# A change to a kernel

A Trainium2 kernel in raw Bass. Each change is traced through the code before it is run; then its result is given, and at the end why.

## The inputs

From the reference program:

~~~python
kernel_name = 'mk_hybrid_d1_jaxref_r8_de7de4'
~~~

The reference program's inputs, by name, type and shape:

~~~text
L0_attn_a_x: float32 [4, 256, 512]
L0_attn_a_Wq_down: float32 [512, 64]
L0_attn_a_Wq_up: float32 [64, 512]
L0_attn_a_Wq_rope: float32 [512, 8192]
L0_attn_a_Wkv_down: float32 [512, 64]
L0_attn_a_Wk_up: float32 [64, 512]
L0_attn_a_Wv_up: float32 [64, 512]
L0_attn_a_Wk_rope: float32 [512, 64]
L0_attn_a_Wo: float32 [512, 512]
L0_attn_b_in_proj_w: float32 [18560, 512]
L0_attn_b_conv_w: float32 [10240, 1, 4]
L0_attn_b_conv_b: float32 [10240]
L0_attn_b_dt_bias: float32 [128]
L0_attn_b_A_log: float32 [128]
L0_attn_b_D: float32 [128]
L0_attn_b_norm_w: float32 [8192]
L0_attn_b_out_proj_w: float32 [512, 8192]
L0_ffn_lora_A: float32 [8, 16, 512]
L0_ffn_lora_B: float32 [8, 512, 16]
L0_ffn_W: float32 [512, 512]
L0_ffn_bias: float32 [512]
L0_ffn_lora_weights: float32 [8]
~~~

## The kernel

This version passes the check below. Parts that the changes do not touch are left out, as marked.

~~~python
import math
from contextlib import ExitStack
import concourse.bass as bass
from concourse import mybir
ds = bass.ds
F32 = mybir.dt.float32
F16 = mybir.dt.float16
BF16 = mybir.dt.bfloat16
ALU = mybir.AluOpType
ACT = mybir.ActivationFunctionType
AX = mybir.AxisListType
P = 128
TOK = 1024
TT = TOK // P
D = 512
DC = D // P
NB = 4
HALF = 512
PAIRS = 64
GROUPS = 8
GP = PAIRS // GROUPS
NT = 80
GATE_T, HS_T, B_T, C_T, DT_T = 0, PAIRS, 2 * PAIRS, 2 * PAIRS + GROUPS, 2 * PAIRS + 2 * GROUPS
TAPS, BIAS, SKIP = slice(0, 4), 4, 5
INTER = 8192
EPS = 1e-5
XS = 256.0
WS = 256.0
# ... lines 29 to 32 left out
def split_passes(hi_l, lo_l, hi_r, lo_r):
    return ((hi_l, hi_r), (hi_l, lo_r), (lo_l, hi_r))
def alone(eng, held):
    eng.sem_inc(held, 1)
def build(nc, d, out):
    with ExitStack() as ctx:
        def sb(name, shape, dt=F32, c=ctx):
            return c.enter_context(nc.sbuf_tensor(name, shape, dt))
        m = Shared()
        m.x = sb("x_resid", [P, TT, D])
        m.ident = sb("ident", [P, P])
        m.identb = sb("identb", [P, P], BF16)
        m.ones = sb("ones", [P, 1])
        m.eps = sb("eps", [P, 1])
        m.bias = sb("bias_rows", [P, D])
        m.xh = sb("xT_hi", [P, DC, TOK], F16)
        m.xl = sb("xT_lo", [P, DC, TOK], F16)
        m.sem = lambda name: ctx.enter_context(nc.semaphore(name))
        m.held = m.sem("held")
        m.stage_sems = [m.sem("stage_" + n) for n in ("stats", "moments", "sd", "rstd", "recip", "normed", "turned",
                                                      "hi", "taken", "product", "added", "bias_added")]
        m.stage_counts = {s: 2 for s in m.stage_sems}
        m.bank = [ctx.enter_context(nc.psum_tensor(f"bank{i}", [P, 512], F32)) for i in range(8)]
        m.weff_kept = nc.dram_tensor("weff_kept", [2, P, DC, D], F16, kind="Internal").ap()
        m.weff_moved = m.sem("weff_moved")
        m.pair_cut = nc.dram_tensor("pair_cut", [PAIRS, P, 4 * D], F16, kind="Internal").ap()
        m.bc_cut = nc.dram_tensor("bc_cut", [2 * GROUPS + 1, P, 2 * D], F16, kind="Internal").ap()
        m.out_cut = nc.dram_tensor("out_cut", [2, D, INTER], F16, kind="Internal").ap()
        m.cut_stored, m.bc_stored = [m.sem(f"cut_stored{k}") for k in range(2)], m.sem("cut_bc_stored")
        m.pair_landed, m.bc_landed = [m.sem(f"pair_turned_landed{k}") for k in range(2)], m.sem("bc_turned_landed")
        m.rows_landed = m.sem("rows_landed")
        m.dt_proj = m.sem("dt_proj")
        m.chan = sb("chan", [P, NT, 8])
# ... lines 66 to 70 left out
            m.weff = [sb(f"weff_{p}", [P, DC, D], F16, c=early) for p in "hl"]
            m.conv_rows = sb("conv_rows", [NT, P * 4], c=early)
            m.bias_rows = sb("conv_bias_rows", [NT, P], c=early)
            m.skip_rows = sb("skip_rows", [2, PAIRS], c=early)
            m.halves = sb("halves", [2, P], c=early)
            m.dt_w = sb("dt_w", [P, 2 * DC, P], F16, c=early)
            m.halves_set = m.sem("halves_set")
# ... lines 78 to 84 left out
        def sb(name, shape, dt=F32):
            return c.enter_context(nc.sbuf_tensor(name, shape, dt))
        def sem(name):
            return m.sem(name)
        w_raw, weff = sb("w_raw", [P, DC, D]), sb("weff", [P, DC, D])
# ... lines 90 to 97 left out
        lora_ready, added = sem("lora_ready"), sem("lora_added")
# ... lines 99 to 155 left out
            def _(act):
                for c_ in range(DC):
                    act.wait_ge(w_turned, c_ + 1)
                    nc.scalar.activation(weff[:, c_, :], m.bank[1 + c_ % 2][:, :], ACT.Copy
                                         ).then_inc(w_copied, 1)
                for c_ in range(DC):
                    act.wait_ge(added, c_ + 1)
                    nc.scalar.activation(weff_p[0][:, c_, :], weff[:, c_, :], ACT.Copy, scale=WS).then_inc(weff_hi, 1)
# ... lines 164 to 180 left out
def token_stage(nc, m, name, c, split=False, weights=None, bias=None, heads_out=None,
                weights_to=None, weights_from=None, loads=None):
    def sb(n, shape, dt=F32):
        return c.enter_context(nc.sbuf_tensor(f"{name}_{n}", shape, dt))
    stats = sb("stats", [P, TT, 6])
    moments = sb("moments", [P, TT, 2])
    rstd = sb("rstd", [P, TT])
    recip = sb("recip", [P, 2, P]) if heads_out is not None else None
    tile_n = [sb(f"tile{k}", [P, D]) for k in range(2)]
    parts = isinstance(weights, list)
    if parts:
        tile_p = [[sb(f"turned_{p}{k}", [P, DC, P], F16) for p in "hl"] for k in range(2)]
# ... lines 193 to 198 left out
    was = dict(m.stage_counts)
    for s, on, n in ((stats_done, ln, TT), (moments_done, ln, TT), (sd_done, ln, 2), (rstd_done, ln, 2),
                     (recip_done, not ln, TT), (normed, True, TT), (turned, True, TT), (hi_done, split or parts, TT),
                     (taken, True, TT), (product, not split, TT), (added, not split, TT),
                     (bias_added, bias is not None, TT)):
        m.stage_counts[s] += n if on else 0
    with nc.Block() as block:
        @block.sync
        def _(sp):
            if loads is not None:
                loads(sp)
            if weights_to is not None:
                for p in range(2):
                    sp.dma_start(weights_to[p], weights[p][:, :, :]).then_inc(m.weff_moved, 16)
                sp.wait_ge(m.weff_moved, 32)
            if weights_from is not None:
                for p in range(2):
                    sp.dma_start(weights[p][:, :, :], weights_from[p]).then_inc(m.weff_moved, 16)
# ... lines 217 to 285 left out
        def _(pool):
            if bias is not None:
                with pool.Fori(0, TT) as t:
                    pool.wait_ge(normed, was[normed] + t + 1)
                    nc.gpsimd.tensor_tensor(m.x[:, ds(t, 1), :], m.x[:, ds(t, 1), :],
                                            bias[:, :].unsqueeze(1), ALU.add).then_inc(bias_added, 1)
# ... lines 292 to 315 left out
        def _(pe):
            def turn(t, k):
                pe.wait_ge(normed, was[normed] + t + 1)
                pe.wait_ge(taken, was[taken] + t - 1)
                for c_ in range(DC):
                    last = nc.tensor.transpose(m.bank[k][:, c_ * P:(c_ + 1) * P],
                                               tile_n[k][:, c_ * P:(c_ + 1) * P], m.ident[:, :])
                last.then_inc(turned, 1)
            def multiply(t, k):
# ... lines 325 to 328 left out
                if parts:
                    passes = [ab for c_ in range(DC) for ab in split_passes(
                        tile_p[k][0][:, c_, :], tile_p[k][1][:, c_, :], weights[0][:, c_, :], weights[1][:, c_, :])]
                else:
                    passes = [(tile_t[k][:, c_, :], weights[:, c_, :]) for c_ in range(DC)]
# ... lines 334 to 346 left out
def turn_pair(m, sp, n, k):
    sp.dma_start(m.w_pair[k][:, :, :], m.pair_cut[ds(n, 1)].rearrange("a p x -> (a p) x"), transpose=True
                 ).then_inc(m.pair_landed[k], 16)
def turn_bc(m, sp, g):
    for z in range(2):
        sp.dma_start(m.w_bc[:, 2 * DC * z:2 * DC * (z + 1), :],
                     m.bc_cut[ds(g + GROUPS * z, 1)].rearrange("a p x -> (a p) x"), transpose=True
                     ).then_inc(m.bc_landed, 16)
def attention(nc, m, d, c):
    def sb(n, shape, dt=F32):
        return c.enter_context(nc.sbuf_tensor(n, shape, dt))
    def sem(n):
        return m.sem(n)
    Q_R = QS / (XS * WS)
# ... lines 361 to 366 stand in the diff
    q_a = [sb(f"q_a{k}", [P, 2, TOK], F16) for k in range(4)]
    q_b = [sb(f"q_b{k}", [P, 2, TOK], F16) for k in range(4)]
    vals = sb("vals", [P, TT, P, 5])
    wo = sb("wo", [P, DC, D])
    rope_raw = [sb(f"rope_raw{k}", [P, DC, P]) for k in range(2)]
    w_rope = d["L0_attn_a_Wq_rope"].rearrange("(c p) n -> p c n", p=P)
    qc_rows = nc.dram_tensor("qc_rows", [3 * D, TOK], F16, kind="Internal").ap()
    kc_rows = nc.dram_tensor("kc_rows", [3 * D, TOK], F16, kind="Internal").ap()
    out_rows = nc.dram_tensor("out_rows", [PAIRS, P, 512], F32, kind="Internal").ap()
    wo_landed = sem("wo_landed")
    rope_landed = [sem(f"rope_landed{k}") for k in range(2)]
    with ExitStack() as c2:
        def sb2(n, shape, dt=F32):
            return c2.enter_context(nc.sbuf_tensor(n, shape, dt))
# ... lines 381 to 402 left out
        with nc.Block() as block:
# ... lines 404 to 428 left out
            def _(pool):
                for k in range(4):
                    nc.gpsimd.memset(q_b[k][64:128, :, :], 0.0).then_inc(rows_set, 1)
                for k in range(2):
                    nc.gpsimd.memset(key_m[k][64:128, :], 0.0).then_inc(rows_set, 1)
                    nc.gpsimd.memset(key_b[k][64:65, :], MAX_S).then_inc(rows_set, 1)
                pool.wait_ge(rows_set, 8)
                nc.gpsimd.memset(vals[:, :, :, 4:5], 1.0).then_inc(rows_set, 1)
# ... lines 437 to 465 left out
            def _(act):
# ... lines 467 to 472 left out
                for h in range(2):
                    act.wait_ge(lat_ready, h + 3)
                    nc.scalar.activation(key_a[:, h * HALF:(h + 1) * HALF], m.bank[h][:, :], ACT.Copy,
                                         scale=Q_R).then_inc(lat_hi, 1)
# ... lines 477 to 486 left out
            def _(dve):
# ... lines 488 to 493 left out
                for h in range(2):
                    cols = slice(h * HALF, (h + 1) * HALF)
                    dve.wait_ge(lat_hi, h + 1)
                    nc.vector.scalar_tensor_tensor(key_lo[:, cols], m.bank[h][0:64, :], Q_R, key_a[0:64, cols],
                                                   ALU.mult, ALU.subtract).then_inc(lat_lo, 1)
                for n in range(16):
                    w, g, h = n // 8, n % 8 // 2, n % 2
                    cols = slice(h * HALF, (h + 1) * HALF)
                    dve.wait_ge(c_hi, n + 1)
                    nc.vector.scalar_tensor_tensor(content[w][1][:, g, cols], m.bank[4 + n % 4][:, :], QS,
                                                   content[w][0][:, g, cols], ALU.mult, ALU.subtract
                                                   ).then_inc(c_lo, 1)
    out_landed = [sem(f"out_rows_landed{k}") for k in range(2)]
# ... lines 507 to 514 stand in the diff
            for g in groups:
                sp.dma_start(mixed[:, g, :].rearrange("p (h b q) -> p h b q", h=2, b=2)[:, :, b, :],
                             stored[32 * g:32 * g + 32, b, 0:4]).then_inc(landed, 16)
    with ExitStack() as c2:
        def sb2(n, shape, dt=F32):
            return c2.enter_context(nc.sbuf_tensor(n, shape, dt))
        rope = [[sb2(f"rope_{p}{k}", [P, DC, P], F16) for p in "hl"] for k in range(2)]
# ... lines 522 to 552 left out
        def after(eng, s, n):
            if not isinstance(n, int) or n > 0:
                eng.wait_ge(s, n)
        def walk(eng, step):
            step(0, 0)
            with eng.Fori(0, 14) as i:
                for k in range(1, 5):
# ... lines 560 to 565 stand in the diff
                def load_rope(pr, k):
                    after(sp, rope_split, pr - 1)
                    sp.dma_start(rope_raw[k % 2][:, :, :], w_rope[:, :, ds(pr * P, P)]
                                 ).then_inc(rope_landed[k % 2], 16)
                def load_queries(pr, k):
                    after(sp, st_ready, pr * 8 - 24)
                    for e in range(2):
                        at = MAX_ROW + 1 + 12 * e
# ... lines 574 to 596 left out
                def store(pr, k):
                    sp.wait_ge(ot_out, pr + 1)
                    sp.dma_start(out_rows[ds(pr, 1)].rearrange("a p q -> (a p) q"), ot[k % 2][:, :]
                                 ).then_inc(out_landed[k % 2], 16)
                def step(pr, k):
# ... lines 602 to 609 left out
                        move_max(pr + 1, k + 1)
                    if has(pr - 1):
# ... lines 612 to 620 stand in the diff
                for n in range(3):
                    load_queries(n, n)
# ... lines 623 to 631 left out
                move_max(0, 0)
# ... lines 633 to 638 stand in the diff
                    nc.gpsimd.memset(neg_max[k][:, :], 0.0).then_inc(neg_cleared, 1)
                def value_slot(pr, k):
                    after(pool, vals_done, pr * 2 - 2)
                    alone(pool, m.held)
                    nc.gpsimd.tensor_copy(vals_k[k % 2][:, :, :, :].rearrange("p t e v -> p t (e v)"),
                                          vals[:, :, ds(pr * 2, 2), :].rearrange("p t e v -> p t (e v)")
                                          ).then_inc(vslot_ready, 1)
# ... lines 646 to 671 left out
                def step(pr, k):
# ... lines 673 to 703 left out
                    pool.dma_start(m.pair_cut[ds(pr, 1)].rearrange("a p x -> (a p) x"),
                                   pair_p[k % 2].rearrange("p z s n -> p (z s n)")).then_inc(m.cut_stored[k % 2], 16)
# ... lines 706 to 709 left out
                load_bc(8 * GROUPS)
# ... lines 711 to 714 left out
                pool.wait_ge(cut_done, 12)
# ... lines 716 to 721 stand in the diff
                    cols = slice(h * HALF, (h + 1) * HALF)
                    if third == 0:
                        if h == 0:
                            pe.wait_ge(rope_split, pr + 1)
                        after(pe, q_lo, pr * 2 + h - 1)
                    passes = [ab for c_ in range(DC) for ab in split_passes(
                        rope[k % 2][0][:, c_, :], rope[k % 2][1][:, c_, :], m.xh[:, c_, cols], m.xl[:, c_, cols])]
# ... lines 729 to 793 left out
                        scores_for_max(n, n, u)
# ... lines 795 to 800 stand in the diff
                    act.wait_ge(rope_landed[k % 2], (pr - k % 2) * 8 + 16)
                    after(act, proj_done, pr * 2 - 2)
                    nc.scalar.activation(rope[k % 2][0][:, :, :], rope_raw[k % 2][:, :, :], ACT.Copy, scale=WS
                                         ).then_inc(rope_hi, 1)
                def queries(pr, k, h):
# ... lines 806 to 809 left out
                    nc.scalar.activation(q_p[k % 2][0][:, h * HALF:(h + 1) * HALF], proj_bank[h][:, :],
                                         ACT.Copy, scale=Q_R).then_inc(q_hi, 1)
# ... lines 812 to 852 left out
                        cut_rope(n + 2, n + 2)
# ... lines 854 to 859 stand in the diff
                    dve.wait_ge(rope_hi, pr + 1)
                    nc.vector.scalar_tensor_tensor(*[t[:, :, :].rearrange("p c n -> p (c n)") for t in
                                                     (rope[k % 2][1], rope_raw[k % 2])], WS,
                                                   rope[k % 2][0][:, :, :].rearrange("p c n -> p (c n)"),
                                                   ALU.mult, ALU.subtract).then_inc(rope_split, 1)
                def queries(pr, k, h):
                    cols = slice(h * HALF, (h + 1) * HALF)
                    dve.wait_ge(q_hi, pr * 2 + h + 1)
                    nc.vector.scalar_tensor_tensor(q_p[k % 2][1][:, cols], proj_bank[h][:, :], Q_R,
                                                   q_p[k % 2][0][:, cols], ALU.mult, ALU.subtract).then_inc(q_lo, 1)
# ... lines 870 to 874 left out
                def maximum(pr, k, n):
# ... lines 876 to 879 left out
                    nc.vector.tensor_reduce(neg_max[k % 2][:, e * 8 + 2 * b:e * 8 + 2 * b + 2], s_bank[n % 2][:, :]
                                            .rearrange("p (t k) -> p t k", t=2), AX.X, ALU.max,
                                            negate=True).then_inc(max_done, 1)
                def step(pr, k):
# ... lines 884 to 887 left out
                    for n in range(8):
                        if has(pr + 2):
# ... lines 890 to 895 stand in the diff
                cut_rope(1, 1)
# ... lines 897 to 901 left out
                for n in range(2):
# ... lines 903 to 1141 stand in the diff
    def sem(n):
        return m.sem(n)
    OUT_S = 1 / (XS * WS)
    DT_, AC_, DEC_ = 0, 16, 32
    chan = m.chan
    steps = sb("steps", [P, PAIRS, 40])
# ... lines 1148 to 1150 left out
    conv = [sb(f"conv{h}", [P, HALF]) for h in range(2)]
# ... lines 1152 to 1168 left out
    gated_p = [[sb(f"gated_{p}{k}", [P, GP, P], F16) for p in "hl"] for k in range(2)]
# ... lines 1170 to 1177 left out
        sem(n) for n in ("diff_done", "decay_done", "g_done", "y_ready", "off_ready"))
# ... lines 1179 to 1183 left out
    var_ready, sd_done, rstd_done, out_ready, out_added = (
        sem(n) for n in ("var_ready", "sd_done", "ssm_rstd_done", "out_ready", "out_added"))
    rstd_ready, out_scaled, out_hi, out_lo = (
        sem(n) for n in ("rstd_ready", "out_scaled", "out_hi", "out_lo"))
# ... lines 1188 to 1192 left out
     biased) = m.stage_sems
    was = m.stage_counts
    stored = sem("stored")
    weff = [w[:, :, :].rearrange("p (c a) n -> p c (a n)", c=DC) for w in w_pair]
# ... lines 1197 to 1468 left out
            def ffn(t):
                pe.wait_ge(lo_done, was[lo_done] + t + 1)
                if t >= 2:
                    pe.wait_ge(added, was[added] + t - 1)
                passes = [ab for c_ in range(DC) for ab in split_passes(
                    ln_parts[t % 2][0][:, c_, :], ln_parts[t % 2][1][:, c_, :], weff[0][:, c_, :], weff[1][:, c_, :])]
                for i, (x, w) in enumerate(passes):
                    last = nc.tensor.matmul(b_ffn[t % 2][:, :], x, w, start=i == 0, stop=i == len(passes) - 1)
                last.then_inc(product, 1)
# ... lines 1478 to 1632 left out
            def deviation(t):
                act.wait_ge(moments_done, was[moments_done] + t + 1)
                nc.scalar.activation(ln_rstd[:, t:t + 1], ln_moments[:, t, 1:2], ACT.Sqrt, bias=m.eps[:, 0:1]
                                     ).then_inc(ln_sd_done, 1)
# ... lines 1637 to 1795 left out
            def measure(t):
                dve.wait_ge(out_added, (GROUPS - 1) * TT + t + 1 + CREDIT)
                nc.vector.bn_stats(ln_stats[:, t, :], m.x[:, t, :]).then_inc(stats_done, 1)
                dve.wait_ge(stats_done, was[stats_done] + t + 1)
                nc.vector.bn_aggr(ln_moments[:, t, :], ln_stats[:, t, :]).then_inc(moments_done, 1)
            def normalise(t):
                dve.wait_ge(ln_sd_done, was[ln_sd_done] + t + 1)
                nc.vector.reciprocal(ln_rstd[:, t:t + 1], ln_rstd[:, t:t + 1]).then_inc(ln_rstd_done, 1)
                dve.wait_ge(ln_rstd_done, was[ln_rstd_done] + t + 1)
                if t >= 2:
                    dve.wait_ge(turned, was[turned] + t - 1)
                nc.vector.tensor_scalar(ln_tile[t % 2][:, :], m.x[:, t, :], ln_moments[:, t, 0:1],
                                        ln_rstd[:, t:t + 1], ALU.subtract, ALU.mult).then_inc(normed, 1)
# ... lines 1809 to 1814 left out
            def add_ffn(t):
                dve.wait_ge(product, was[product] + t + 1)
                dve.wait_ge(biased, was[biased] + t + 1)
                nc.vector.scalar_tensor_tensor(m.x[:, t, :], b_ffn[t % 2][:, :], OUT_S, m.x[:, t, :],
                                               ALU.mult, ALU.add).then_inc(added, 1)
# ... lines 1820 to 1842 left out
            def weigh(n, k, u):
                h, e = u // 2, u % 2
                pool.wait_ge(decay_done, n * 4 + u + 1)
                pool.wait_ge(y_ready, n * 4 + (2 * h - 2 + CREDIT))
                nc.gpsimd.tensor_tensor(g_t[u][:, :], acum_k[k][:, e, h * HALF:(h + 1) * HALF],
                                        cb_diag[:, 4 * h:4 * h + 4, :].rearrange("p t l -> p (t l)"), ALU.mult
                                        ).then_inc(g_done, 1)
# ... lines 1850 to 1925 left out
~~~

## The check

Each version is built for the chip and then run in the instruction-level simulator with its race detector on. The run must end, and the outputs must be finite and agree with the reference within bounds. A version can fail by a data race, a semaphore race, a deadlock, NaN or inf, wrong values, a read of memory that it has not written, or a refusal by the build. The simulator fills memory that was never written with NaN and refuses most reads of bytes that still belong to an earlier tile.

## Change 1, to the kernel above

~~~diff
--- before.py
+++ after.py
@@ -361,6 +361,7 @@
     EXP_SCALE = 1.0 / (QS * QS * (4 + 64) ** 0.5)
     MAX_ROW, MAX_S = 64, 32768.0
     ROWS = MAX_ROW + 1 + 24
+    EARLY = PAIRS - 6
     key_a = sb("key_a", [P, TOK], F16)
     key_b = [sb(f"key_b{k}", [P, TOK], F16) for k in range(2)]
     key_m = [sb(f"key_m{k}", [P, TOK], F16) for k in range(2)]
@@ -507,8 +508,16 @@
     mixed = sb("mixed", [P, DC, TOK])
     total = sb("total", [P, TOK])
     early_landed, late_landed = sem("mix_early_landed"), sem("mix_late_landed")
+    stored = out_rows.rearrange("n (e b v) (h q) -> (n e) b v h q", e=2, b=2, h=2)
+    def load_late(sp, sums):
+        for h in range(2):
+            for b in range(2):
+                at = 32 * (2 * h + b)
+                sp.dma_start(sums[at:at + 32, :], stored[96:P, b, 4, h]).then_inc(late_landed, 16)
+        for b in range(2):
+            sp.dma_start(mixed[:, DC - 1, :].rearrange("p (h b q) -> p h b q", h=2, b=2)[:, :, b, :],
+                         stored[96:P, b, 0:4]).then_inc(late_landed, 16)
     def load_mixed(sp, groups, rows, landed):
-        stored = out_rows.rearrange("n (e b v) (h q) -> (n e) b v h q", e=2, b=2, h=2)
         for b in range(2):
             sp.dma_start(total[rows, :].rearrange("p (h b q) -> p h b q", h=2, b=2)[:, :, b, :], stored[rows, b, 4]
                          ).then_inc(landed, 16)
@@ -560,6 +569,8 @@
                     step(i * 4 + k, k % 4)
             for pr in range(57, PAIRS):
                 step(pr, pr % 4)
+        rest = between(nc, m, rope, vals[:, :, :, :].rearrange("p t h v -> p (t h v)"), wo, wo_landed, mixed, total,
+                       out_landed, early_landed, late_landed, load_late, vslot_ready)
         with nc.Block() as block:
             @block.sync
             def _(sp):
@@ -612,9 +623,9 @@
                         store(pr - 1, k + 3)
                     if has(pr + 3):
                         move_queries(pr + 3, k + 3)
-                    if isinstance(pr, int) and pr == PAIRS - 2:
+                    if isinstance(pr, int) and pr == EARLY:
                         for j in range(2):
-                            sp.wait_ge(out_landed[j], 31 * 16 + 1)
+                            sp.wait_ge(out_landed[j], EARLY // 2 * 16 - 15)
                         load_mixed(sp, range(DC - 1), slice(0, 96), early_landed)
                 for k in range(2):
                     sp.sem_inc(out_landed[k], 1)
@@ -633,6 +644,7 @@
                 move_queries(2, 2)
                 walk(sp, step)
                 store(PAIRS - 1, PAIRS - 1)
+                rest.sync(sp)
             @block.gpsimd
             def _(pool):
                 for k in range(2):
@@ -716,6 +728,7 @@
                 store_bc(8 * GROUPS)
                 load_bc(0)
                 walk(pool, step)
+                rest.gpsimd(pool)
             @block.tensor
             def _(pe):
                 def project(pr, k, h, third):
@@ -795,6 +808,10 @@
                 turn_max(0, 0)
                 walk(pe, step)
                 values(PAIRS - 1, PAIRS - 1, 1)
+                pe.wait_ge(q_lo, PAIRS * 2)
+                pe.wait_ge(max_done, PAIRS * 8)
+                pe.wait_ge(neg_out, PAIRS)
+                rest.tensor(pe, st_taken=(exp_done, PAIRS * 8), ot_taken=(ot_out, PAIRS))
             @block.scalar
             def _(act):
                 def cut_rope(pr, k):
@@ -854,6 +871,7 @@
                 take_max(0, 0)
                 walk(act, step)
                 take_outputs(PAIRS - 1, PAIRS - 1)
+                rest.scalar(act)
             @block.vector
             def _(dve):
                 def cut_rope(pr, k):
@@ -890,6 +908,9 @@
                             maximum(pr + 2, k + 2, n)
                         if n == 5 and has(pr + 3):
                             queries(pr + 3, k + 3, 1)
+                    if isinstance(pr, int) and pr == PAIRS - 1:
+                        dve.wait_ge(vslot_ready, PAIRS)
+                        rest.invert_early(dve)
                     low_pair(pr, k)
                 dve.wait_ge(neg_cleared, 2)
                 cut_rope(0, 0)
@@ -903,239 +924,253 @@
                     for u in range(8):
                         maximum(n, n, u)
                 walk(dve, step)
-    between(nc, m, d, wo, wo_landed, mixed, total, out_landed, early_landed, late_landed, load_mixed)
-def between(nc, m, d, wo, wo_landed, mixed, total, out_landed, early_landed, late_landed, load_mixed):
-    with ExitStack() as c:
-        def sb(n, shape, dt=F32):
-            return c.enter_context(nc.sbuf_tensor("bt_" + n, shape, dt))
-        def sem(n):
-            return m.sem("bt_" + n)
-        spread_w = sb("spread_w", [P, P, 4])
-        stats = [sb(f"stats{s}", [P, TT, 6]) for s in range(2)]
-        moments = [sb(f"moments{s}", [P, TT, 2]) for s in range(2)]
-        rstd = [sb(f"rstd{s}", [P, TT]) for s in range(2)]
-        tile_n = [[sb(f"normed{s}{k}", [P, D]) for k in range(2)] for s in range(2)]
-        parts = [[sb(f"turned_{p}{k}", [P, DC, P], F16) for p in "hl"] for k in range(2)]
-        spread_set = sem("spread_set")
-        inverted_late, spread, mixed_done = (sem(n) for n in ("inverted_late", "spread", "mixed"))
-        rows_turned, chan_set = sem("rows_turned"), sem("chan_set")
-        (stats_done, moments_done, sd_done, rstd_done, recip_done, normed, turned, hi_done, lo_done, product, added,
-         biased) = m.stage_sems
-        was = dict(m.stage_counts)
-        for s in m.stage_sems:
-            m.stage_counts[s] += {recip_done: 4, biased: TT}.get(s, 2 * TT)
-        LAG = 2
-        def nth(signal, s, t):
-            before = min(t + 1, TT) + max(0, t - LAG) if s == 0 else min(t + LAG + 1, TT) + t + 1
-            return was[signal] + before
-        wo_bank, ffn_bank = (m.bank[5], m.bank[6]), (m.bank[7], m.bank[2])
-        turn_bank = ((m.bank[3], m.bank[4]), (m.bank[0], m.bank[1]))
-        spread_bank = (*ffn_bank, *turn_bank[1])
-        QUARTER = TOK // 4
-        with nc.Block() as block:
-            @block.sync
-            def _(sp):
-                for k in range(2):
-                    sp.wait_ge(out_landed[k], 32 * 16 + 1)
-                load_mixed(sp, (DC - 1,), slice(96, P), late_landed)
-                for k in range(2):
-                    sp.wait_ge(m.cut_stored[k], 16 * PAIRS)
-                sp.wait_ge(m.bc_stored, 16 * (2 * GROUPS + 1))
-                sp.wait_ge(m.rows_landed, 16 * 5)
-                sp.dma_start(m.dt_w[:, :, :], m.bc_cut[2 * GROUPS], transpose=True).then_inc(m.rows_landed, 16)
-                turn_bc(m, sp, 0)
-                for n in range(2):
-                    turn_pair(m, sp, n, n)
-                for p in range(2):
-                    sp.dma_start(m.weff_kept[p], m.weff[p][:, :, :]).then_inc(m.weff_moved, 16)
-                sp.wait_ge(m.weff_moved, 32)
-            @block.gpsimd
-            def _(pool):
-                for t in range(TT):
-                    pool.wait_ge(normed, nth(normed, 0, t))
-                    nc.gpsimd.tensor_tensor(m.x[:, t, :], m.x[:, t, :], m.bias[:, :], ALU.add).then_inc(biased, 1)
-            @block.tensor
-            def _(pe):
-                def turn_rows():
-                    pe.wait_ge(m.rows_landed, 16 * 5)
-                    pe.wait_ge(m.halves_set, 3)
-                    conv = m.conv_rows[:, :].rearrange("t (p k) -> t k p", k=4)
-                    for k in range(4):
-                        nc.tensor.transpose(wo_bank[0][:, k * NT:(k + 1) * NT], conv[:, k, :],
-                                            m.ident[0:NT, 0:NT])
-                    nc.tensor.transpose(wo_bank[1][:, 0:NT], m.bias_rows[:, :], m.ident[0:NT, 0:NT])
-                    nc.tensor.matmul(wo_bank[1][:, NT:NT + PAIRS], m.halves[:, :], m.skip_rows[:, :],
-                                     start=True, stop=True).then_inc(rows_turned, 1)
-                def spread_group(n, rows):
-                    g, h = n // 2, n % 2
-                    if n >= 4:
-                        pe.wait_ge(mixed_done, n - 3)
-                    nc.tensor.matmul(spread_bank[n % 4][:, :],
-                                     spread_w[rows, 32 * g:32 * g + 32, :].rearrange("p h v -> p (h v)"),
-                                     total[rows, h * HALF:(h + 1) * HALF], start=True, stop=True).then_inc(spread, 1)
-                def out_product(t, groups):
-                    if t >= 2:
-                        pe.wait_ge(added, nth(added, 0, t - 2))
-                    for g in groups:
-                        last = nc.tensor.matmul(wo_bank[t % 2][:, :], mixed[:, g, t * P:(t + 1) * P], wo[:, g, :],
-                                                start=g == 0, stop=g == DC - 1)
-                    if g == DC - 1:
-                        last.then_inc(product, 1)
-                def turn(s, t):
-                    pe.wait_ge(normed, nth(normed, s, t))
-                    if t >= 2:
-                        pe.wait_ge(lo_done, nth(lo_done, s, t - 2))
-                    for c_ in range(DC):
-                        last = nc.tensor.transpose(turn_bank[s][t % 2][:, c_ * P:(c_ + 1) * P],
-                                                   tile_n[s][t % 2][:, c_ * P:(c_ + 1) * P], m.ident[:, :])
-                    last.then_inc(turned, 1)
-                def ffn(t):
-                    pe.wait_ge(lo_done, nth(lo_done, 0, t))
-                    if t >= 2:
-                        pe.wait_ge(added, nth(added, 1, t - 2))
-                    passes = [ab for c_ in range(DC) for ab in split_passes(
-                        parts[t % 2][0][:, c_, :], parts[t % 2][1][:, c_, :], m.weff[0][:, c_, :], m.weff[1][:, c_, :])]
-                    for i, (x, w) in enumerate(passes):
-                        last = nc.tensor.matmul(ffn_bank[t % 2][:, :], x, w, start=i == 0, stop=i == len(passes) - 1)
+                rest.vector(dve)
+def between(nc, m, parts, place, wo, wo_landed, mixed, total, out_landed, early_landed, late_landed, load_late, vslot_ready):
+    used = [0]
+    def view(columns):
+        used[0] += columns
+        return place[:, used[0] - columns:used[0]]
+    def sem(n):
+        return m.sem("bt_" + n)
+    spread_w = view(4 * P).rearrange("p (h v) -> p h v", v=4)
+    stats = [view(TT * 6).rearrange("p (t x) -> p t x", t=TT) for s in range(2)]
+    moments = [view(TT * 2).rearrange("p (t x) -> p t x", t=TT) for s in range(2)]
+    rstd = [view(TT) for s in range(2)]
+    tile_n = [[view(D) for k in range(2)] for s in range(2)]
+    late = view(TOK // 4)
+    spread_set = sem("spread_set")
+    inverted_late, spread, mixed_done = (sem(n) for n in ("inverted_late", "spread", "mixed"))
+    rows_turned, chan_set = sem("rows_turned"), sem("chan_set")
+    (stats_done, moments_done, sd_done, rstd_done, recip_done, normed, turned, hi_done, lo_done, product, added,
+     biased) = m.stage_sems
+    was = dict(m.stage_counts)
+    for s in m.stage_sems:
+        m.stage_counts[s] += {recip_done: 4, biased: TT}.get(s, 2 * TT)
+    LAG = 2
+    def nth(signal, s, t):
+        before = min(t + 1, TT) + max(0, t - LAG) if s == 0 else min(t + LAG + 1, TT) + t + 1
+        return was[signal] + before
+    wo_bank, ffn_bank = (m.bank[5], m.bank[6]), (m.bank[7], m.bank[2])
+    turn_bank = ((m.bank[3], m.bank[4]), (m.bank[0], m.bank[1]))
+    spread_bank = (*ffn_bank, *turn_bank[1])
+    rows_bank = turn_bank[0][0]
+    QUARTER = TOK // 4
+    class Rest:
+        @staticmethod
+        def sync(sp):
+            sp.wait_ge(vslot_ready, PAIRS)
+            for k in range(2):
+                sp.wait_ge(out_landed[k], 32 * 16 + 1)
+            load_late(sp, late)
+            for k in range(2):
+                sp.wait_ge(m.cut_stored[k], 16 * PAIRS)
+            sp.wait_ge(m.bc_stored, 16 * (2 * GROUPS + 1))
+            sp.wait_ge(m.rows_landed, 16 * 5)
+            sp.dma_start(m.dt_w[:, :, :], m.bc_cut[2 * GROUPS], transpose=True).then_inc(m.rows_landed, 16)
+            turn_bc(m, sp, 0)
+            for n in range(2):
+                turn_pair(m, sp, n, n)
+            for p in range(2):
+                sp.dma_start(m.weff_kept[p], m.weff[p][:, :, :]).then_inc(m.weff_moved, 16)
+            sp.wait_ge(m.weff_moved, 32)
+        @staticmethod
+        def gpsimd(pool):
+            for t in range(TT):
+                pool.wait_ge(normed, nth(normed, 0, t))
+                nc.gpsimd.tensor_tensor(m.x[:, t, :], m.x[:, t, :], m.bias[:, :], ALU.add).then_inc(biased, 1)
+        @staticmethod
+        def tensor(pe, st_taken, ot_taken):
+            def turn_rows():
+                pe.wait_ge(m.rows_landed, 16 * 5)
+                pe.wait_ge(m.halves_set, 3)
+                conv = m.conv_rows[:, :].rearrange("t (p k) -> t k p", k=4)
+                for k in range(4):
+                    nc.tensor.transpose(rows_bank[:, k * NT:(k + 1) * NT], conv[:, k, :],
+                                        m.ident[0:NT, 0:NT])
+                nc.tensor.transpose(rows_bank[:, 4 * NT:5 * NT], m.bias_rows[:, :], m.ident[0:NT, 0:NT])
+                nc.tensor.matmul(rows_bank[:, 5 * NT:5 * NT + PAIRS], m.halves[:, :], m.skip_rows[:, :],
+                                 start=True, stop=True).then_inc(rows_turned, 1)
+            def spread_group(n, rows):
+                g, h = n // 2, n % 2
+                if n >= 4:
+                    pe.wait_ge(mixed_done, n - 3)
+                nc.tensor.matmul(spread_bank[n % 4][:, :],
+                                 spread_w[rows, 32 * g:32 * g + 32, :].rearrange("p h v -> p (h v)"),
+                                 total[rows, h * HALF:(h + 1) * HALF], start=True, stop=True).then_inc(spread, 1)
+            def spread_late(h):
+                pe.wait_ge(mixed_done, h + 3)
+                for b in range(2):
+                    rows = slice(32 * (2 * h + b), 32 * (2 * h + b) + 32)
+                    last = nc.tensor.matmul(spread_bank[2 + h][:, b * QUARTER:(b + 1) * QUARTER],
+                                            spread_w[rows, rows, :].rearrange("p h v -> p (h v)"),
+                                            late[rows, :], start=True, stop=True, skip_group_check=True)
+                last.then_inc(spread, 1)
+            def out_product(t, groups):
+                if t >= 2:
+                    pe.wait_ge(added, nth(added, 0, t - 2))
+                for g in groups:
+                    last = nc.tensor.matmul(wo_bank[t % 2][:, :], mixed[:, g, t * P:(t + 1) * P], wo[:, g, :],
+                                            start=g == 0, stop=g == DC - 1)
+                if g == DC - 1:
                     last.then_inc(product, 1)
-                def steps_half(h):
-                    pe.wait_ge(m.rows_landed, 16 * 6)
-                    pe.wait_ge(added, nth(added, 0, TT - 1))
-                    pe.wait_ge(lo_done, nth(lo_done, 1, 4 * h + 3))
-                    cols = slice(h * HALF, (h + 1) * HALF)
-                    passes = [ab for c_ in range(DC) for ab in split_passes(
-                        m.dt_w[:, c_, :], m.dt_w[:, DC + c_, :], m.xh[:, c_, cols], m.xl[:, c_, cols])]
-                    for i, (w, x) in enumerate(passes):
-                        last = nc.tensor.matmul(wo_bank[h][:, :], w, x, start=i == 0, stop=i == len(passes) - 1)
-                    last.then_inc(m.dt_proj, 1)
-                turn_rows()
-                pe.wait_ge(spread_set, 1)
-                pe.wait_ge(recip_done, was[recip_done] + 4)
-                for n in range(4):
-                    spread_group(n, slice(0, 96))
-                for n in range(4, 6):
-                    spread_group(n, slice(0, 96))
-                pe.wait_ge(chan_set, 3)
-                pe.wait_ge(wo_landed, 16)
-                for t in range(2):
-                    pe.wait_ge(mixed_done, 5)
-                    out_product(t, range(DC - 1))
-                for h in range(2):
-                    pe.wait_ge(inverted_late, 2 * h + 2)
-                    spread_group(6 + h, slice(0, P))
-                for i in range(TT + 3):
-                    if i < TT:
-                        pe.wait_ge(mixed_done, 7 + i // 4)
-                        out_product(i, range(DC - 1, DC) if i < 2 else range(DC))
-                    if 0 <= i - 1 < TT:
-                        turn(0, i - 1)
-                    if 0 <= i - 2 < TT:
-                        ffn(i - 2)
-                    if i == TT + 1:
-                        steps_half(0)
-                    if 0 <= i - 3 < TT:
-                        turn(1, i - 3)
-                steps_half(1)
-            @block.scalar
-            def _(act):
-                def deviation(s, t):
-                    act.wait_ge(moments_done, nth(moments_done, s, t))
-                    nc.scalar.activation(rstd[s][:, t:t + 1], moments[s][:, t, 1:2], ACT.Sqrt, bias=m.eps[:, 0:1]
-                                         ).then_inc(sd_done, 1)
-                def high(s, t):
-                    act.wait_ge(turned, nth(turned, s, t))
-                    if s == 0 and t >= 2:
-                        act.wait_ge(product, nth(product, 1, t - 2))
-                    to = (parts[t % 2][0][:, :, :], m.xh[:, :, t * P:(t + 1) * P])[s]
-                    nc.scalar.activation(to, turn_bank[s][t % 2][:, :].rearrange("p (c q) -> p c q", c=DC), ACT.Copy,
-                                         scale=XS).then_inc(hi_done, 1)
-                act.wait_ge(m.rows_landed, 16 * 5)
-                act.wait_ge(rows_turned, 1)
-                for to, frm, scale in (
-                        (m.chan[:, :, TAPS], wo_bank[0][:, 0:4 * NT].rearrange("p (k t) -> p t k", k=4), 1 / (XS * WS)),
-                        (m.chan[:, :, BIAS:BIAS + 1], wo_bank[1][:, 0:NT].unsqueeze(2), 1.0),
-                        (m.chan[:, 0:PAIRS, SKIP:SKIP + 1],
-                         wo_bank[1][:, NT:NT + PAIRS].unsqueeze(2), 1.0)):
-                    nc.scalar.activation(to, frm, ACT.Copy, scale=scale).then_inc(chan_set, 1)
-                for i in range(TT + 3):
-                    if i < TT:
-                        deviation(0, i)
-                    if 0 <= i - 1 < TT:
-                        high(0, i - 1)
-                    if 0 <= i - 2 < TT:
-                        deviation(1, i - 2)
-                    if 0 <= i - 3 < TT:
-                        high(1, i - 3)
-            @block.vector
-            def _(dve):
-                def weigh(n):
-                    g, h = n // 2, n % 2
-                    cols = slice(h * HALF, (h + 1) * HALF)
-                    dve.wait_ge(spread, n + 1)
-                    nc.vector.tensor_tensor(mixed[:, g, cols], mixed[:, g, cols], spread_bank[n % 4][:, :], ALU.mult
-                                            ).then_inc(mixed_done, 1)
-                def add_product(t):
-                    dve.wait_ge(product, nth(product, 0, t))
-                    nc.vector.tensor_tensor(m.x[:, t, :], m.x[:, t, :], wo_bank[t % 2][:, :], ALU.add
-                                            ).then_inc(added, 1)
-                def add_ffn(t):
-                    dve.wait_ge(product, nth(product, 1, t))
-                    dve.wait_ge(biased, was[biased] + t + 1)
-                    nc.vector.scalar_tensor_tensor(m.x[:, t, :], ffn_bank[t % 2][:, :], 1 / (XS * WS), m.x[:, t, :],
-                                                   ALU.mult, ALU.add).then_inc(added, 1)
-                def measure(s, t):
-                    dve.wait_ge(added, nth(added, s, t))
-                    nc.vector.bn_stats(stats[s][:, t, :], m.x[:, t, :]).then_inc(stats_done, 1)
-                    dve.wait_ge(stats_done, nth(stats_done, s, t))
-                    nc.vector.bn_aggr(moments[s][:, t, :], stats[s][:, t, :]).then_inc(moments_done, 1)
-                def normalise(s, t):
-                    dve.wait_ge(sd_done, nth(sd_done, s, t))
-                    nc.vector.reciprocal(rstd[s][:, t:t + 1], rstd[s][:, t:t + 1]).then_inc(rstd_done, 1)
-                    dve.wait_ge(rstd_done, nth(rstd_done, s, t))
-                    if t >= 2:
-                        dve.wait_ge(turned, nth(turned, s, t - 2))
-                    nc.vector.tensor_scalar(tile_n[s][t % 2][:, :], m.x[:, t, :], moments[s][:, t, 0:1],
-                                            rstd[s][:, t:t + 1], ALU.subtract, ALU.mult).then_inc(normed, 1)
-                def low(s, t):
-                    dve.wait_ge(hi_done, nth(hi_done, s, t))
-                    if s == 0:
-                        hi, lo = (parts[t % 2][p][:, :, :].rearrange("p c q -> p (c q)") for p in range(2))
-                        frm = turn_bank[s][t % 2][:, :]
-                    else:
-                        hi, lo = m.xh[:, :, t * P:(t + 1) * P], m.xl[:, :, t * P:(t + 1) * P]
-                        frm = turn_bank[s][t % 2][:, :].rearrange("p (c q) -> p c q", c=DC)
-                    nc.vector.scalar_tensor_tensor(lo, frm, XS, hi, ALU.mult, ALU.subtract).then_inc(lo_done, 1)
-                nc.vector.tensor_copy(spread_w[:, :, :], m.ident[:, :].unsqueeze(2).to_broadcast([P, P, 4])
-                                      ).then_inc(spread_set, 1)
-                dve.wait_ge(early_landed, 16 * 2 * DC)
-                for q in range(4):
-                    cols = slice(q * QUARTER, (q + 1) * QUARTER)
-                    nc.vector.reciprocal(total[0:96, cols], total[0:96, cols]).then_inc(recip_done, 1)
-                for n in range(4):
-                    weigh(n)
-                for n in range(4, 6):
-                    weigh(n)
-                dve.wait_ge(late_landed, 16 * 4)
-                for q in range(4):
-                    cols = slice(q * QUARTER, (q + 1) * QUARTER)
-                    nc.vector.reciprocal(total[96:P, cols], total[96:P, cols]).then_inc(inverted_late, 1)
-                    if q >= 2:
-                        weigh(4 + q)
-                for i in range(TT + 3):
-                    if i < TT:
-                        add_product(i)
-                        measure(0, i)
-                    if 0 <= i - 1 < TT:
-                        low(0, i - 1)
-                    if i < TT:
-                        normalise(0, i)
-                    if 0 <= i - 2 < TT:
-                        add_ffn(i - 2)
-                        measure(1, i - 2)
-                    if 0 <= i - 3 < TT:
-                        low(1, i - 3)
-                    if 0 <= i - 2 < TT:
-                        normalise(1, i - 2)
+            def turn(s, t):
+                pe.wait_ge(normed, nth(normed, s, t))
+                if t >= 2:
+                    pe.wait_ge(lo_done, nth(lo_done, s, t - 2))
+                for c_ in range(DC):
+                    last = nc.tensor.transpose(turn_bank[s][t % 2][:, c_ * P:(c_ + 1) * P],
+                                               tile_n[s][t % 2][:, c_ * P:(c_ + 1) * P], m.ident[:, :])
+                last.then_inc(turned, 1)
+            def ffn(t):
+                pe.wait_ge(lo_done, nth(lo_done, 0, t))
+                if t >= 2:
+                    pe.wait_ge(added, nth(added, 1, t - 2))
+                passes = [ab for c_ in range(DC) for ab in split_passes(
+                    parts[t % 2][0][:, c_, :], parts[t % 2][1][:, c_, :], m.weff[0][:, c_, :], m.weff[1][:, c_, :])]
+                for i, (x, w) in enumerate(passes):
+                    last = nc.tensor.matmul(ffn_bank[t % 2][:, :], x, w, start=i == 0, stop=i == len(passes) - 1)
+                last.then_inc(product, 1)
+            def steps_half(h):
+                pe.wait_ge(m.rows_landed, 16 * 6)
+                pe.wait_ge(added, nth(added, 0, TT - 1))
+                pe.wait_ge(lo_done, nth(lo_done, 1, 4 * h + 3))
+                cols = slice(h * HALF, (h + 1) * HALF)
+                passes = [ab for c_ in range(DC) for ab in split_passes(
+                    m.dt_w[:, c_, :], m.dt_w[:, DC + c_, :], m.xh[:, c_, cols], m.xl[:, c_, cols])]
+                for i, (w, x) in enumerate(passes):
+                    last = nc.tensor.matmul(wo_bank[h][:, :], w, x, start=i == 0, stop=i == len(passes) - 1)
+                last.then_inc(m.dt_proj, 1)
+            turn_rows()
+            pe.wait_ge(spread_set, 1)
+            pe.wait_ge(recip_done, was[recip_done] + 4)
+            for n in range(4):
+                spread_group(n, slice(0, 96))
+            for n in range(4, 6):
+                spread_group(n, slice(0, 96))
+            pe.wait_ge(chan_set, 3)
+            pe.wait_ge(wo_landed, 16)
+            pe.wait_ge(*st_taken)
+            pe.wait_ge(*ot_taken)
+            for t in range(2):
+                pe.wait_ge(mixed_done, 5)
+                out_product(t, range(DC - 1))
+            pe.wait_ge(inverted_late, 1)
+            for h in range(2):
+                spread_late(h)
+            for i in range(TT + 3):
+                if i < TT:
+                    pe.wait_ge(mixed_done, 7 + i // 4)
+                    out_product(i, range(DC - 1, DC) if i < 2 else range(DC))
+                if 0 <= i - 1 < TT:
+                    turn(0, i - 1)
+                if 0 <= i - 2 < TT:
+                    ffn(i - 2)
+                if i == TT + 1:
+                    steps_half(0)
+                if 0 <= i - 3 < TT:
+                    turn(1, i - 3)
+            steps_half(1)
+        @staticmethod
+        def scalar(act):
+            def deviation(s, t):
+                act.wait_ge(moments_done, nth(moments_done, s, t))
+                nc.scalar.activation(rstd[s][:, t:t + 1], moments[s][:, t, 1:2], ACT.Sqrt, bias=m.eps[:, 0:1]
+                                     ).then_inc(sd_done, 1)
+            def high(s, t):
+                act.wait_ge(turned, nth(turned, s, t))
+                if s == 0 and t >= 2:
+                    act.wait_ge(product, nth(product, 1, t - 2))
+                to = (parts[t % 2][0][:, :, :], m.xh[:, :, t * P:(t + 1) * P])[s]
+                nc.scalar.activation(to, turn_bank[s][t % 2][:, :].rearrange("p (c q) -> p c q", c=DC), ACT.Copy,
+                                     scale=XS).then_inc(hi_done, 1)
+            act.wait_ge(m.rows_landed, 16 * 5)
+            act.wait_ge(rows_turned, 1)
+            for to, frm, scale in (
+                    (m.chan[:, :, TAPS], rows_bank[:, 0:4 * NT].rearrange("p (k t) -> p t k", k=4), 1 / (XS * WS)),
+                    (m.chan[:, :, BIAS:BIAS + 1], rows_bank[:, 4 * NT:5 * NT].unsqueeze(2), 1.0),
+                    (m.chan[:, 0:PAIRS, SKIP:SKIP + 1],
+                     rows_bank[:, 5 * NT:5 * NT + PAIRS].unsqueeze(2), 1.0)):
+                nc.scalar.activation(to, frm, ACT.Copy, scale=scale).then_inc(chan_set, 1)
+            for i in range(TT + 3):
+                if i < TT:
+                    deviation(0, i)
+                if 0 <= i - 1 < TT:
+                    high(0, i - 1)
+                if 0 <= i - 2 < TT:
+                    deviation(1, i - 2)
+                if 0 <= i - 3 < TT:
+                    high(1, i - 3)
+        @staticmethod
+        def invert_early(dve):
+            nc.vector.tensor_copy(spread_w[:, :, :], m.ident[:, :].unsqueeze(2).to_broadcast([P, P, 4])
+                                  ).then_inc(spread_set, 1)
+            dve.wait_ge(early_landed, 16 * 2 * DC)
+            for q in range(4):
+                cols = slice(q * QUARTER, (q + 1) * QUARTER)
+                nc.vector.reciprocal(total[0:96, cols], total[0:96, cols]).then_inc(recip_done, 1)
+        @staticmethod
+        def vector(dve):
+            def weigh(n):
+                g, h = n // 2, n % 2
+                cols = slice(h * HALF, (h + 1) * HALF)
+                dve.wait_ge(spread, n + 1)
+                nc.vector.tensor_tensor(mixed[:, g, cols], mixed[:, g, cols], spread_bank[n % 4][:, :], ALU.mult
+                                        ).then_inc(mixed_done, 1)
+            def add_product(t):
+                dve.wait_ge(product, nth(product, 0, t))
+                nc.vector.tensor_tensor(m.x[:, t, :], m.x[:, t, :], wo_bank[t % 2][:, :], ALU.add
+                                        ).then_inc(added, 1)
+            def add_ffn(t):
+                dve.wait_ge(product, nth(product, 1, t))
+                dve.wait_ge(biased, was[biased] + t + 1)
+                nc.vector.scalar_tensor_tensor(m.x[:, t, :], ffn_bank[t % 2][:, :], 1 / (XS * WS), m.x[:, t, :],
+                                               ALU.mult, ALU.add).then_inc(added, 1)
+            def measure(s, t):
+                dve.wait_ge(added, nth(added, s, t))
+                nc.vector.bn_stats(stats[s][:, t, :], m.x[:, t, :]).then_inc(stats_done, 1)
+                dve.wait_ge(stats_done, nth(stats_done, s, t))
+                nc.vector.bn_aggr(moments[s][:, t, :], stats[s][:, t, :]).then_inc(moments_done, 1)
+            def normalise(s, t):
+                dve.wait_ge(sd_done, nth(sd_done, s, t))
+                nc.vector.reciprocal(rstd[s][:, t:t + 1], rstd[s][:, t:t + 1]).then_inc(rstd_done, 1)
+                dve.wait_ge(rstd_done, nth(rstd_done, s, t))
+                if t >= 2:
+                    dve.wait_ge(turned, nth(turned, s, t - 2))
+                nc.vector.tensor_scalar(tile_n[s][t % 2][:, :], m.x[:, t, :], moments[s][:, t, 0:1],
+                                        rstd[s][:, t:t + 1], ALU.subtract, ALU.mult).then_inc(normed, 1)
+            def low(s, t):
+                dve.wait_ge(hi_done, nth(hi_done, s, t))
+                if s == 0:
+                    hi, lo = (parts[t % 2][p][:, :, :].rearrange("p c q -> p (c q)") for p in range(2))
+                    frm = turn_bank[s][t % 2][:, :]
+                else:
+                    hi, lo = m.xh[:, :, t * P:(t + 1) * P], m.xl[:, :, t * P:(t + 1) * P]
+                    frm = turn_bank[s][t % 2][:, :].rearrange("p (c q) -> p c q", c=DC)
+                nc.vector.scalar_tensor_tensor(lo, frm, XS, hi, ALU.mult, ALU.subtract).then_inc(lo_done, 1)
+            for n in range(4):
+                weigh(n)
+            for n in range(4, 6):
+                weigh(n)
+            dve.wait_ge(late_landed, 16 * 6)
+            nc.vector.reciprocal(late[:, :], late[:, :]).then_inc(inverted_late, 1)
+            for n in range(6, 8):
+                weigh(n)
+            for i in range(TT + 3):
+                if i < TT:
+                    add_product(i)
+                    measure(0, i)
+                if 0 <= i - 1 < TT:
+                    low(0, i - 1)
+                if i < TT:
+                    normalise(0, i)
+                if 0 <= i - 2 < TT:
+                    add_ffn(i - 2)
+                    measure(1, i - 2)
+                if 0 <= i - 3 < TT:
+                    low(1, i - 3)
+                if 0 <= i - 2 < TT:
+                    normalise(1, i - 2)
+    return Rest
 def state_space(nc, m, d, c, out):
     def sb(n, shape, dt=F32):
         return c.enter_context(nc.sbuf_tensor(n, shape, dt))
~~~

### Trace

1. Hunks in order.
- `EARLY = PAIRS - 6` = 58.
- `stored` is hoisted. `load_late` is new: 4 loads into `sums`, 2 into `mixed`, on `late_landed`.
- `rest = between(...)` is called before the block. It is given `rope` as `parts` and `vals` flattened as `place`.
- sync: the early load moves from step 62 to step 58, with a new `out_landed` threshold; `rest.sync` is appended.
- gpsimd, scalar and vector: their tails are appended. `rest.invert_early` runs in DVE step 63, behind `vslot_ready`.
- tensor: waits on `q_lo`, `max_done`, `neg_out`, then `rest.tensor` with `st_taken` and `ot_taken`.
- `between`: the separate block and its allocations go. Row turns move from banks 5/6 to bank 3. The last head group uses `late` and `spread_late`.

2. Views over `vals`. `vals` is [128, 8, 128, 5] fp32, or 5120 columns. Views: `spread_w` 512, `stats` 2 x 48 = 96, `moments` 2 x 16 = 32, `rstd` 2 x 8 = 16, `tile_n` 4 x 512 = 2048, `late` 256. The sum is 2960, below 5120, and all are disjoint. `parts` was [P, DC, P] F16 for each of "hl" and k; `rope` has exactly that shape and nesting. Nothing is newly allocated.

3. Early load threshold. The initial `sp.sem_inc(out_landed[k], 1)` gives 1. At step 58, `store(pr - 1, ...)` has issued pairs 0..57, 29 of each parity, so the ceiling is 29*16+1 = 465. The new wait is 58//2*16-15 = 449 = 28*16+1, which is pairs 0..55. Which pairs are needed? Rows 0..95 of `(n e)` are pairs 0..47. Groups 0..2 of `mixed` also take rows 0..95. So 24 stores of each parity must have landed.

4. Can the in-flight stores of 56 and 57 fill the count early? DMA completion is not FIFO, so this matters. Store 56 follows `ot_out` >= 57, whose producer had to refill `ot[0]` while store 54 was its last reader. The guard in `take_outputs` is left out; if it is the usual reuse wait, at most one store per parity is in flight and 449 is reached before store 56 issues. Even without relying on that line, 449 of 465 leaves only 16 increments missing on a semaphore with five later stores (48..56 even) behind pair 46. The passing code needs the reuse guard for `ot` anyway, because there are only two buffers. The DRAM ranges of pairs 56+ and 0..47 are disjoint.

5. Early counts: for each b, one `total` DMA and three `mixed` DMAs, 8 in all, 128. `dve.wait_ge(early_landed, 16 * 2 * DC)` asks 128, the full value.

6. Overlaying `vals`. Last reader: `value_slot(63)` on Pool, whose copy increments `vslot_ready`; 64 copies give 64. DVE waits for PAIRS before writing `spread_w`. SP waits for PAIRS before `load_late` writes `late`. ACT writes `rstd` only after `moments_done`, which DVE raises later. PE only reads. All writers are behind the last read.

7. Can DVE's wait in step 63 deadlock? `value_slot(63)` needs `vals_done` >= 124, meaning values of pairs 0..61. It precedes any use of pair 63's value slot. DVE's `maximum` and `queries` work has finished by then; only `low_pair(63)` is behind the wait. Pool would have to wait on `low_pair(63)` before `value_slot(63)` to form a cycle. Pool's step body is left out; no printed line does that. `early_landed` depends on SP at step 58, which does not need DVE step 63.

8. `rope` reuse. ACT `high(0, 0)` writes `rope[0][0]` after `turned`. That transpose follows PE's projections and PE's wait on `q_lo` >= 128, which DVE raises after its own `cut_rope` reads. DVE `low` follows `hi_done`. For t >= 2, `product` guards it. The same chain covers `m.xh` and `m.xl`, read by the projections and overwritten by s = 1.

9. PSUM without the block barrier. Bank 3 is written by `turn_rows`, banks 7, 2, 0, 1 by spreading, after `q_lo` 128 (projection banks), `max_done` 512 (score banks) and `neg_out` 64. Banks 5 and 6 are written only after `st_taken` 512 and `ot_taken` 64; bank 4 later still, by `turn(0, 1)`. The bank assignments in attention are left out. With two projection banks, two `s_bank`, and one negation bank, the early five fit {0,1,2,3,7}, leaving {4,5,6}; the printed waits agree with that split.

10. Bank 3 contents: 4*80 + 80 + 64 = 464 columns, at most 512. ACT reads after `rows_turned`; PE waits `chan_set` 3 before `turn(0, 0)` overwrites it. The `start=True` matmul clears bits only, and the transposed data needs no accumulation.

11. Late layout. `load_late` places heads 96..127 of quarter (h, b) on partitions 32(2h+b)..+31, 256 columns each: all 128 rows are written. `stored[96:P, b, 4, h]` is [32, 256], matching. `spread_late(h)` uses `spread_w[rows, rows, :]`, a 32x32 identity repeated by 4, giving [32, 128]; the product is [128, 256] at column b*256. Column order h, b, q matches `mixed`. Values are right.

12. Late counts: 4 + 2 = 6 DMAs, 96, and DVE waits `16 * 6`. `inverted_late` goes to 1 and PE waits 1. `spread_late(0)` waits `mixed_done` 3, that is `weigh(2)` having read `spread_bank[2]`; `spread_late(1)` waits 4. `spread` rises to 7 and 8, as `weigh(6)` and `weigh(7)` ask. Both read banks n % 4 = 2, 3, matching 2 + h. The second matmul's `start=True` clears bits of the bank, not the first half's data.

13. Row tiles. In `spread_late` two matmuls from rows 0..31 and 32..63 (then 64..95 and 96..127) write one bank back to back with no wait. The Trainium skill's PSUM page says different row tiles must not write one bank x quadrant at once, and that this raises a collision on silicon. Does the check see it? Both writes are one engine's, to disjoint columns; the TensorE page says matmuls start and end in program order. Whether the simulator models row-tile concurrency is not shown. This is the open risk. Start partitions 0/32/64/96 are legal tile positions.

14. Output product. `wo_bank[0]` and `[1]` hold open groups while `spread_late` writes banks 0 and 1, which are other banks. `mixed_done` 5 covers groups 0..2 for half 0, used by t = 0, 1. Then 7 + i//4 gives 7 for t 0..3 and 8 for t 4..7.

15. Tail of SP: `out_landed` 32*16+1 = 513 is the full count before late rows are read. `cut_stored`, `bc_stored` and `rows_landed` waits are kept ahead of the transposes. Stage counts use `was` taken at the call, and the increments (4, 8, 16) match the tails.

16. Weighing: counts, layout and reuse close on printed lines. The riskiest new access is `spread_w` over `vals`, closed by `dve.wait_ge(vslot_ready, PAIRS)`. Remaining doubts are the row tiles sharing a bank in step 13, and the hidden bank map and Pool step. The forecast is that the version passes.

Verdict before the run: it passes the check (chance of passing: 70 in 100).

### Result

The version failed with a data race.

~~~text
PsumBankConflict: PSUM bank conflict (core 0): PE WRITE(bank0) and the earlier PE WRITE(bank0) both use PSUM bank 0, partitions 0-31, and nothing orders them: the earlier instruction is PE instruction #4819 and engine PE is only synchronized with PE instructions through #4812. PSUM collision: two Tensor Engine matmuls from different row tiles (stationary operands at SBUF partitions 0 and 32, tiling mode 32x128) write the same PSUM bank quadrant (partitions 0-127 and 0-127) without ordering. The PE array runs different row tiles of one tiling mode concurrently; on trn2 this is NRT error 1004 (PSUM_COLLISION) at 4 or more fp32 columns per matmul and silently wrong sums at 1-2 columns.
Prior Instruction I-3121 :  PE Matmult wait:S[bt_mixed]>=3 out=[dt.float32@bank0_set:[[512, 128], [1, 256]]] in=[dt.float32@vals_set+2704:[[5120, 32], [1, 256]], dt.float32@vals_set:[[5120, 32], [1, 128]]] start_tensor_calc=True stop_tensor_calc=True tile_size=(32, 128) tile_position=(0, 0) 
Current Instruction I-3122 :  PE Matmult out=[dt.float32@bank0_set+256:[[512, 128], [1, 256]]] in=[dt.float32@vals_set+166544:[[5120, 32], [1, 256]], dt.float32@vals_set+163968:[[5120, 32], [1, 128]]] start_tensor_calc=True stop_tensor_calc=True tile_size=(32, 128) tile_position=(32, 0)  update:S[bt_spread]++1
~~~

## Trying a fix

Step 13 found it: I-3121 and I-3122 are `spread_late(0)` with b = 0 and 1, row tiles 0 and 32, both in bank 0. A repair must order them or give both one row tile; contracting all 128 rows does so without another semaphore, for h = 1 too.

~~~diff
--- before.py
+++ after.py
@@ -1003,6 +1003,6 @@
                     rows = slice(32 * (2 * h + b), 32 * (2 * h + b) + 32)
                     last = nc.tensor.matmul(spread_bank[2 + h][:, b * QUARTER:(b + 1) * QUARTER],
-                                            spread_w[rows, rows, :].rearrange("p h v -> p (h v)"),
-                                            late[rows, :], start=True, stop=True, skip_group_check=True)
+                                            spread_w[:, rows, :].rearrange("p h v -> p (h v)"),
+                                            late[:, :], start=True, stop=True, skip_group_check=True)
                 last.then_inc(spread, 1)
             def out_product(t, groups):
~~~

Both operands now span partitions 0 to 127, so each matmul uses the whole array and queue order suffices. The identity columns in `rows` select the same 32 rows of `late`; the other rows add zero if their reciprocals are finite. `inverted_late` covers all of `late` and `spread_set` all of `spread_w`, so no count or space changes. The remaining risk is a fault hidden in later tails or in the left-out bank map. Chance of passing: 84 in 100.

The patched version passed the check.

The run confirms that full-height operands end the conflict for both `h`; it was not run on a chip. The patch cures the fault: the row tiles themselves are gone, and no wait is added. It gives up the 32-row contraction, keeps the packed `late` and its single reciprocal, and makes each product depend on finite values in all of `late`. The try said that a repair must order the two writes or give both one row tile; writing the two halves to different banks would also have kept them apart. The run reports no further fault, but the early-load threshold and the bank map still rest on left-out lines.

## Why change 1 failed

The rule goes by bank and quadrant, not by columns: two TensorE writes from different row tiles of one tiling mode into one bank and quadrant collide unless something orders them. It comes from the Trainium skill's PSUM page, which reports error 1004 at 4 or more fp32 columns, so a chip would be harmed. Before the change, `spread_group(6 + h, slice(0, P))` made one full-height matmul per bank.

The trace in hindsight. Step 13 reached the exact place and rule, then left it open with "Whether the simulator models row-tile concurrency is not shown." The check fails a version for a data race, and the skill's PSUM page gives measured harm for this very form, so an unordered pair certain on every schedule should have decided the forecast. The step also set "matmuls start and end in program order" against the rule. The TensorE page has matmuls of different row tiles overlapping, about 4 ns apart in start, so program order does not keep their writes apart. The absent wait between `b = 0` and `b = 1` was printed.

Step 9 inferred a bank map for attention from the waits; that map is not printed, so the step did not prove that the early banks are free. Step 16 nevertheless said that reuse closes "on printed lines", although steps 4, 7 and 9 each leaned on lines left out. Step 4 likewise rested partly on a supposed "usual reuse wait". Its fallback, that only 16 increments are missing, does not prove that pair 46 has landed, because one store is worth 16. Step 16 also named `spread_w` over `vals` as the riskiest new access; the riskiest was the pair of writes in step 13. The message touches neither the bank map nor the early-load threshold, and the patched version passed with both unchanged.

To carry over. When a change splits a contraction into matmuls whose operands start at different 32-partition offsets, check that no two of them in one tiling mode write one PSUM bank and quadrant without a wait or an explicit drain between them. Disjoint columns and issue order on TensorE do not separate different row tiles of one tiling mode.
